# A change to a kernel

A Trainium2 kernel in Tile for eight cores. Each change is traced through the code before it is run; then its result is given, and at the end why.

## The inputs

From the reference program:

~~~python
kernel_name = 'mk_flamingo_gated_d1_seqx_r4_c3582e'
~~~

The reference program's inputs, by name, type and shape, before any split over the cores:

~~~text
x: bfloat16 [16, 256, 512]
ctx_1024: bfloat16 [16, 256, 256]
fside_BxSx2_0: bfloat16 [16, 256, 2]
g_xattn: bfloat16 [1]
g_ffn: bfloat16 [1]
L0_xattn_Wq: bfloat16 [512, 512]
L0_xattn_Wkv: bfloat16 [256, 1024]
L0_xattn_Wout: bfloat16 [512, 512]
L0_xattn_bout: bfloat16 [512]
L0_ffn_gate_w: bfloat16 [512, 8]
L0_ffn_up_w: bfloat16 [512, 2048]
L0_ffn_down_w: bfloat16 [2048, 512]
L0_ffn_expert_weight: bfloat16 [512, 512]
L0_ffn_ln_gamma: bfloat16 [512]
L0_ffn_ln_beta: bfloat16 [512]
~~~

## The kernel

This version passes the check below.

~~~python
import numpy as np
import ml_dtypes
import concourse.bass as bass
from concourse import mybir
from contextlib import ExitStack
from concourse.kernels.custom_comms.operand import get_peer_info
from concourse.libnrt import PhysicalAddress, logical_to_physical_core_id
BF = mybir.dt.bfloat16
F32 = mybir.dt.float32
I32 = mybir.dt.int32
ACT = mybir.ActivationFunctionType
OP = mybir.AluOpType
ENG = mybir.EngineType
AX = mybir.AxisListType
NB = 2
NTOK = 256
EPS = 1e-5
MAGIC = 12582912.0
LO, HI = 2.0 ** -64, 2.0 ** 64
def input_shard_spec():
    m = ("core_a", "core_b", "hbm")
    return {
        "x": (m, None, None),
        "ctx_1024": (m, None, None),
        "fside_BxSx2_0": (m, None, None),
    }
def _consts():
    freq = 10000.0 ** (-np.arange(4) / 4.0) / (2 * np.pi)
    r = np.arange(16)
    turns = freq[(r % 8) // 2]
    d = np.arange(128)
    even = ((d // 16) % 2 == 0).astype(np.float32)
    w = np.zeros((128, 35), np.float32)
    w[:, 0:16] = turns * np.where(r % 2 == 0, -1.0, 1.0)
    w[:, 16:32] = turns
    w[:, 32] = even
    w[:, 33] = 1 - even
    w[:, 34] = 1.0
    ident = np.eye(128).astype(ml_dtypes.bfloat16)
    return np.concatenate([ident, w.view(ml_dtypes.bfloat16)], 1)
def kernel(tc, ins, outs):
    nc = tc.nc
    out = outs[0]
    cdata = _consts()
    cdram = nc.inline_tensor(cdata, name="consts_d")
    NCOL = cdata.shape[1]
    groups = [list(range(8))]
    with ExitStack() as st:
        P1 = st.enter_context(tc.tile_pool(name="one", bufs=1))
        PW = st.enter_context(tc.tile_pool(name="work", bufs=2))
        PP = st.enter_context(tc.tile_pool(name="probs", bufs=4))
        PS_L = st.enter_context(tc.tile_pool(name="psl", bufs=2, space=bass.MemoryType.PSUM))
        PS_M = st.enter_context(tc.tile_pool(name="psm", bufs=3, space=bass.MemoryType.PSUM))
        PS_1 = st.enter_context(tc.tile_pool(name="ps1", bufs=1, space=bass.MemoryType.PSUM))
        cst = P1.tile([128, NCOL], BF, name="cst")
        x = [P1.tile([128, 2, 512], BF, name=f"x{b}") for b in range(NB)]
        cx = [P1.tile([128, 2, 256], BF, name=f"cx{b}") for b in range(NB)]
        pos = P1.tile([128, NB * 2, 2], BF, name="pos")
        wq = [P1.tile([128, 4, 256], BF, name=f"wq{i}") for i in range(2)]
        wk = [P1.tile([128, 2, 256], BF, name=f"wk{i}") for i in range(2)]
        wv = P1.tile([128, 2, 512], BF, name="wv")
        wo = P1.tile([128, 4, 512], BF, name="wo")
        we = P1.tile([128, 4, 512], BF, name="we")
        wg = P1.tile([128, 4, 8], BF, name="wg")
        wu = P1.tile([128, 4, 2048], BF, name="wu")
        wd = P1.tile([128, 16, 512], BF, name="wd")
        gx = P1.tile([128, 1], BF, name="gx")
        gf = P1.tile([128, 1], BF, name="gf")
        bo = P1.tile([128, 512], BF, name="bo")
        gam = P1.tile([128, 512], BF, name="gam")
        bet = P1.tile([128, 512], BF, name="bet")
        def bc(ap):
            return ap.unsqueeze(0).to_broadcast([128] + list(ap.shape))
        def rows(ap):
            return ap.rearrange("(k p) n -> p k n", p=128)
        ld = nc.sync.dma_start
        kvv = rows(ins["L0_xattn_Wkv"])
        qv = rows(ins["L0_xattn_Wq"])
        x0v = rows(ins["x"][0])
        ld(out=x[0][:, 0], in_=x0v[:, 0])
        nc.scalar.dma_start(out=cst[:], in_=cdram[:, :])
        ld(out=x[0][:, 1], in_=x0v[:, 1])
        nc.scalar.dma_start(out=pos[:], in_=ins["fside_BxSx2_0"].rearrange("b (t p) d -> p (b t) d", p=128))
        ld(out=cx[0][:], in_=rows(ins["ctx_1024"][0]))
        ld(out=wk[0][:], in_=kvv[:, :, 0:256])
        ld(out=wq[0][:], in_=qv[:, :, 0:256])
        ld(out=wk[1][:], in_=kvv[:, :, 256:512])
        ld(out=wv[:], in_=kvv[:, :, 512:1024])
        ld(out=wq[1][:], in_=qv[:, :, 256:512])
        ld(out=x[1][:], in_=rows(ins["x"][1]))
        ld(out=cx[1][:], in_=rows(ins["ctx_1024"][1]))
        ld(out=gx[:], in_=bc(ins["g_xattn"][:]))
        ld(out=gf[:], in_=bc(ins["g_ffn"][:]))
        ld(out=bo[:], in_=bc(ins["L0_xattn_bout"][:]))
        ld(out=wo[:], in_=rows(ins["L0_xattn_Wout"]))
        upv = rows(ins["L0_ffn_up_w"])
        dnv = rows(ins["L0_ffn_down_w"])
        for i in range(2):
            ld(out=wu[:, :, i * 1024:(i + 1) * 1024], in_=upv[:, :, i * 1024:(i + 1) * 1024])
        ld(out=wg[:], in_=rows(ins["L0_ffn_gate_w"]))
        ld(out=we[:], in_=rows(ins["L0_ffn_expert_weight"]))
        ld(out=gam[:], in_=bc(ins["L0_ffn_ln_gamma"][:]))
        ld(out=bet[:], in_=bc(ins["L0_ffn_ln_beta"][:]))
        for i in range(2):
            ld(out=wd[:, 8 * i:8 * i + 8], in_=dnv[:, 8 * i:8 * i + 8])
        ident = cst[:, 0:128]
        cf = cst[:, 128:NCOL].bitcast(F32)
        maskf = cf[:, 32:34]
        onesf = cf[:, 34:35]
        Va = P1.tile([128, 2, NB * 32, 17], BF, name="Va")
        tabs = P1.tile([128, NB, 2, NTOK], BF, name="tabs")
        xnT = P1.tile([128, NB, 4, NTOK], BF, name="xnT")
        cT = P1.tile([128, NB, 2, NTOK], BF, name="cT")
        KQ = P1.tile([128, 2, NB * 4, NTOK], BF, name="KQ")
        KM = P1.tile([128, NB * 4, NTOK], BF, name="KM")
        xsT = P1.tile([128, 4, NTOK], BF, name="xsT")
        warm = P1.tile([128, 256], BF, name="warm")
        aT = P1.tile([128, NB * 4, NTOK], BF, name="aT")
        x2 = P1.tile([128, NB, 2, 512], F32, name="x2")
        xnT2 = P1.tile([128, NB, 4, NTOK], BF, name="xnT2")
        ysend = P1.tile([128, NB, 2, 512], BF, name="ysend")
        hT = P1.tile([128, 16, NTOK], BF, name="hT")
        recv = [[P1.tile([128, 8, 512], BF, name=f"recv{b}{t}") for t in range(2) if b + t < 2] for b in range(NB)]
        recvh = [P1.tile([128, 8, 256], BF, name=f"recvh{h}") for h in range(2)]
        tgx = P1.tile([128, 1], F32, name="tgx")
        tgf = P1.tile([128, 1], F32, name="tgf")
        gamt = P1.tile([128, 512], BF, name="gamt")
        bett = P1.tile([128, 512], F32, name="bett")
        bot = P1.tile([128, 512], F32, name="bot")
        Rall = P1.tile([128, NB, 4, 2, 8], F32, name="Rall")
        mhalf = P1.tile([128, 8], F32, name="mhalf")
        junk = P1.tile([128, 8], F32, name="junk")
        vcopy = nc.vector.tensor_copy
        SHUF = [i ^ 1 for i in range(32)]
        def acopy(o, i):
            nc.scalar.activation(o, i, ACT.Copy)
        def mmtile(shape, dt, name):
            return PS_M.tile(shape, dt, name=name, tag="mm")
        def stats(src):
            s_ = PW.tile([128, 6], F32, name="st", tag="st", bufs=4)
            nc.vector.bn_stats(s_[:], src)
            return rstd(s_[:])
        def rstd(s_):
            mv = PW.tile([128, 2], F32, name="mv", tag="mv", bufs=6)
            nc.vector.bn_aggr(mv[:], s_)
            ve = PW.tile([128, 1], F32, name="ve", tag="ve", bufs=4)
            rs = PW.tile([128, 1], F32, name="rs", tag="rs", bufs=6)
            nc.gpsimd.tensor_scalar(ve[:], mv[:, 1:2], EPS, None, OP.add)
            nc.gpsimd.tensor_tensor(rs[:], ve[:], mhalf[:, 0:1], OP.pow)
            return mv, rs
        fr = {}
        def x_stats(b, t):
            fr[b, t] = stats(x[b][:, t, :])
        def x_norm(b, t):
            mv, rs = fr[b, t]
            xn = PW.tile([128, 512], BF, name="xn", bufs=3)
            nc.vector.tensor_scalar(xn[:], x[b][:, t, :], mv[:, 0:1], rs[:, 0:1], OP.subtract, OP.mult)
            fr[b, t] = xn
        def transposes(dst, src, n, cp):
            tp_ = mmtile([128, n, 128], BF, "tp_")
            for k in range(n):
                nc.tensor.transpose(tp_[:, k, :], src[:, k * 128:(k + 1) * 128], ident)
            cp(dst, tp_[:])
        def x_front(b, t):
            transposes(xnT[:, b, :, t * 128:(t + 1) * 128], fr[b, t], 4, vcopy)
        def ctx_front(b, cp):
            tp_ = mmtile([128, 2, NTOK], BF, "tpc")
            for t in range(2):
                for k in range(2):
                    nc.tensor.transpose(tp_[:, k, t * 128:(t + 1) * 128], cx[b][:, t, k * 128:(k + 1) * 128], ident)
            cp(cT[:, b], tp_[:])
        turns = P1.tile([128, 2 * NB, 2, 16], F32, name="turns")
        trig = P1.tile([128, 2 * NB, 2, 8, 16], BF, name="trig")
        def angles1():
            n = 2 * NB
            for f in range(2):
                nc.vector.tensor_tensor(
                    turns[:, :, f, :].rearrange("p n (a e) -> p n a e", a=2),
                    pos[:].unsqueeze(3).to_broadcast([128, n, 2, 8]),
                    cf[:, 16 * f:16 * f + 16].rearrange("p (a e) -> p a e", a=2).unsqueeze(1).to_broadcast([128, n, 2, 8]),
                    OP.mult)
            nc.vector.tensor_scalar(turns[:, :, 1, :], turns[:, :, 1, :], 0.25, None, OP.add)
        def angles2():
            rn = PW.tile([128, 2 * NB, 2, 16], F32, name="rn", tag="rn", bufs=1)
            nc.vector.tensor_scalar(rn[:], turns[:], MAGIC, MAGIC, OP.add, OP.subtract)
            nc.vector.tensor_tensor(turns[:], turns[:], rn[:], OP.subtract)
        def angles3(b):
            n = slice(2 * b, 2 * b + 2)
            nc.scalar.activation(trig[:, n].rearrange("p n f h c -> p (n f) h c"),
                                 turns[:, n].rearrange("p n f c -> p (n f) c").unsqueeze(2).to_broadcast([128, 4, 8, 16]),
                                 ACT.Sin, scale=6.2831845)
        def tables(b, cp):
            tp = mmtile([128, 2, NTOK], F32, "tp")
            for f in range(2):
                for t in range(2):
                    nc.tensor.matmul(tp[:, f, t * 128:(t + 1) * 128],
                                     trig[:, 2 * b + t, f].rearrange("p h c -> p (h c)"),
                                     ident, start=True, stop=True)
            cp(tabs[:, b], tp[:])
        def proj(b, *slots, **how):
            proj_rope(b, proj_mm(b, *slots), *slots, **how)
        def proj_mm(b, *slots):
            n = len(slots)
            pr = mmtile([128, n, NTOK], F32, "pr")
            for i, sl in enumerate(slots):
                o, t = sl // 4, sl % 4
                w, rhs, nk = ((wk, cT, 2), (wq, xnT, 4))[o]
                for k in range(nk):
                    nc.tensor.matmul(pr[:, i, :], w[t // 2][:, k, (t % 2) * 128:(t % 2 + 1) * 128], rhs[:, b, k, :],
                                     start=(k == 0), stop=(k == nk - 1))
            return pr
        def proj_rope(b, pr, *slots, pool_add=False, mask=True, direct=False):
            n = len(slots)
            def tab(i):
                return tabs[:, b, i, :].unsqueeze(1).to_broadcast([128, n, NTOK])
            raw = PW.tile([128, n, NTOK], BF, name="raw", tag="raw")
            acopy(raw[:], pr[:])
            ro = PW.tile([128, n, NTOK], BF, name="ro", tag="ro")
            if direct:
                nc.vector.tensor_tensor(ro[:], pr[:], tab(1), OP.mult)
            sh = PW.tile([128, n, NTOK], BF, name="sh", tag="sh")
            nc.vector.stream_shuffle(sh[:], raw[:], SHUF)
            if not direct:
                nc.vector.tensor_tensor(ro[:], raw[:], tab(1), OP.mult)
            nc.vector.tensor_tensor(sh[:], sh[:], tab(0), OP.mult)
            add = nc.gpsimd if pool_add else nc.vector
            i, j = [8 * (sl // 4) + 4 * b + sl % 4 for sl in (slots[0], slots[-1])]
            dst = KQ[:].rearrange("p o u n -> p (o u) n")[:, i:j + 1:max(j - i, 1), :]
            add.tensor_tensor(dst, ro[:], sh[:], OP.add)
            if mask:
                for sl in slots:
                    if sl < 4:
                        masked(b, sl, nc.gpsimd)
        def masked(b, sl, eng):
            eng.tensor_scalar(KM[:, 4 * b + sl, :], KQ[:, 0, 4 * b + sl, :], maskf[:, 1:2], None, OP.mult)
        def v_proj(b, kt, cp):
            pv = mmtile([128, 512], F32, "pv")
            for k in range(2):
                nc.tensor.matmul(pv[:], cT[:, b, k, kt * 128:(kt + 1) * 128], wv[:, k, :], start=(k == 0), stop=(k == 1))
            cp(Va[:, kt, 32 * b:32 * b + 32, 0:16], pv[:].rearrange("p (h c) -> p h c", c=16))
        U_ps = {}
        an_ = {}
        def scores(b, t, e):
            lg = [PS_L.tile([128, 2, 2, NTOK], F32, name="lg", tag="lg") for _ in range(2)]
            order = [(j, kt) for kt in range(2) for j in range(4)]
            if b == 0:
                order.sort(key=lambda jk: jk[0] // 2)
            for j, kt in order:
                r = slice(32 * j, 32 * j + 16 + 16 * e)
                ks = slice(kt * 128, (kt + 1) * 128)
                keys = KM[r, 4 * b + t, ks] if e else KQ[r, 0, 4 * b + t, ks]
                nc.tensor.matmul(lg[j // 2][:, j % 2, kt, :], keys, KQ[r, 1, 4 * b + t, :], start=True, stop=True,
                                 tile_position=(32 * j, 0))
            prs = []
            for jp in range(2):
                pr = PP.tile([128, 2, 2, NTOK], BF, name="pr_", tag="P")
                nc.scalar.activation(pr[:], lg[jp][:], ACT.Exp, scale=0.25)
                prs.append(pr)
            return prs
        def weigh(b, t, e, prs):
            if e == 0:
                U_ps[b, t] = PS_1.tile([128, 2, 8, 17], F32, name="U", tag="U")
            U = U_ps[b, t]
            for j in range(4):
                hh = 2 * j + e
                for qt in range(2):
                    for kt in range(2):
                        nc.tensor.matmul(U[:, qt, hh, :], prs[j // 2][:, j % 2, kt, qt * 128:(qt + 1) * 128],
                                         Va[:, kt, 32 * b + 8 * t + hh, :], start=(kt == 0), stop=(kt == 1),
                                         skip_group_check=True)
            if e == 1:
                R = Rall[:, b, t]
                nc.vector.reciprocal(R, U[:, :, :, 16])
                an = PW.tile([128, 2, 8, 16], BF, name="an")
                nc.vector.tensor_tensor(an[:], U[:, :, :, 0:16], R.unsqueeze(3).to_broadcast([128, 2, 8, 16]), OP.mult)
                an_[b, t] = an
        def attn_T(b, t):
            tp_ = mmtile([128, NTOK], BF, "tpa")
            for qt in range(2):
                nc.tensor.transpose(tp_[:, qt * 128:(qt + 1) * 128], an_[b, t][:, qt].rearrange("p h c -> p (h c)"), ident)
            vcopy(aT[:, 4 * b + t, :], tp_[:])
        flags = []
        def flag():
            Rb = Rall[:].rearrange("p b t q h -> p (b t q h)")
            c = PW.tile([128, 128], F32, name="gc", bufs=1)
            nc.vector.tensor_scalar(c[:], Rb, LO, HI, OP.max, OP.min)
            bad = PW.tile([128, 128], F32, name="gbad", bufs=1)
            bs = PW.tile([128, 1], F32, name="gbs")
            nc.vector.scalar_tensor_tensor(bad[:], c[:], 1.0, Rb, OP.mult, OP.not_equal, accum_out=bs[:])
            flags.append(bs)
        def flag2():
            pf = mmtile([1, 1], F32, "pf")
            nc.tensor.matmul(pf[:], flags[0][:], onesf, start=True, stop=True)
            fl = PW.tile([1, 1], I32, name="gfl")
            vcopy(fl[:], pf[:])
            flags.append(fl)
        def guard():
            rv = nc.values_load(flags[1][0:1, 0:1], engines=(ENG.PE, ENG.Activation, ENG.DVE, ENG.Pool, ENG.SP),
                                min_val=0, max_val=16384)
            with tc.If(rv > 0):
                safe_attention()
                prep(2)
                for t in range(2):
                    out_proj(0, t)
                for t in range(2):
                    norm2(0, t)
                    mid(0, t, vcopy)
                    add_beta(0, t)
                with tc.For_i(0, 16, 1) as m:
                    ws = PW.tile([128, 4, 128], BF, name="ws", bufs=1)
                    vcopy(ws[:], wu[:, :, bass.ds(m * 128, 128)])
                    ph = mmtile([128, NTOK], F32, "ph")
                    for k in range(4):
                        nc.tensor.matmul(ph[:], ws[:, k, :], xnT2[:, 0, k, :], start=(k == 0), stop=(k == 3))
                    r = PW.tile([128, NTOK], BF, name="r1", bufs=1)
                    nc.scalar.activation(r[:], ph[:], ACT.Relu)
                    nc.vector.tensor_tensor(hT[:, bass.ds(m, 1), :].rearrange("p o n -> p (o n)"), r[:], r[:], OP.mult)
                gate(0)
                for t in range(2):
                    gated(0, t)
                down(0, 0, 0, 20, again=True)
        def safe_attention():
            with tc.For_i(0, NB * 4, 1) as u:
                kf = PW.tile([128, 2, NTOK], BF, name="kf", bufs=1)
                vcopy(kf[:, 0], KQ[:, 0, bass.ds(u, 1), :].rearrange("p o n -> p (o n)"))
                vcopy(kf[:, 1], KM[:, bass.ds(u, 1), :].rearrange("p o n -> p (o n)"))
                vf = PW.tile([128, 2, 8, 17], BF, name="vf", bufs=1)
                vcopy(vf[:], Va[:, :, bass.ds(u * 8, 8), :])
                bank = mmtile([128, 512], F32, "bank")
                U = bank[:, 0:136].rearrange("p (h c) -> p h c", c=17)
                ps = bank[:, 136:392]
                pt = ps[:, 0:128].bitcast(BF)
                with tc.For_i(0, 2, 1) as qt:
                    qs = bass.ds(qt * 128, 128)
                    qf = PW.tile([128, 128], BF, name="qf", bufs=1)
                    vcopy(qf[:], KQ[:, 1, bass.ds(u, 1), qs].rearrange("p o n -> p (o n)"))
                    for hh in range(8):
                        j, e = hh // 2, hh % 2
                        r = slice(32 * j, 32 * j + 16 + 16 * e)
                        nc.tensor.matmul(ps, qf[r, :], kf[r, e, :], start=True, stop=True,
                                         tile_position=(32 * j, 0), skip_group_check=True)
                        mx = PW.tile([128, 1], F32, name="fmx")
                        nc.vector.tensor_reduce(mx[:], ps, AX.X, OP.max)
                        nm = PW.tile([128, 1], F32, name="fnm")
                        nc.vector.tensor_scalar(nm[:], mx[:], -0.25, None, OP.mult)
                        pr = PW.tile([128, NTOK], BF, name="fpr")
                        nc.scalar.activation(pr[:], ps, ACT.Exp, bias=nm[:], scale=0.25)
                        for kt in range(2):
                            nc.tensor.transpose(pt[:, kt * 128:kt * 128 + 128], pr[:, kt * 128:kt * 128 + 128], ident)
                        ptc = PW.tile([128, 2, 128], BF, name="fptc")
                        vcopy(ptc[:].rearrange("p k n -> p (k n)"), pt)
                        for kt in range(2):
                            nc.tensor.matmul(U[:, hh, :], ptc[:, kt, :], vf[:, kt, hh, :],
                                             start=(kt == 0), stop=(kt == 1), skip_group_check=True)
                    R = PW.tile([128, 8], F32, name="fR")
                    nc.vector.reciprocal(R[:], U[:, :, 16])
                    an = PW.tile([128, 8, 16], BF, name="fan")
                    nc.vector.tensor_tensor(an[:], U[:, :, 0:16], R[:].unsqueeze(2).to_broadcast([128, 8, 16]), OP.mult)
                    nc.tensor.transpose(pt[:, 0:128], an[:].rearrange("p h c -> p (h c)"), ident)
                    vcopy(aT[:, bass.ds(u, 1), qs].rearrange("p o n -> p (o n)"), pt[:, 0:128])
        def out_proj(b, t):
            po = mmtile([128, 512], F32, "po")
            for k in range(4):
                nc.tensor.matmul(po[:], aT[:, 4 * b + k, t * 128:(t + 1) * 128], wo[:, k, :], start=(k == 0), stop=(k == 3))
            nc.vector.scalar_tensor_tensor(x2[:, b, t, :], po[:], tgx[:, 0:1], x2[:, b, t, :], OP.mult, OP.add)
            fr[b, t] = stats(x2[:, b, t, :])
        def norm2(b, t):
            mv, rs = fr[b, t]
            xn = PW.tile([128, 512], BF, name="xn2", bufs=4)
            nc.vector.tensor_scalar(xn[:], x2[:, b, t, :], mv[:, 0:1], rs[:, 0:1], OP.subtract, OP.mult)
            fr[b, t] = xn
        def mid(b, t, cp):
            transposes(xnT2[:, b, :, t * 128:(t + 1) * 128], fr[b, t], 4, cp)
        def add_beta(b, t):
            nc.gpsimd.tensor_tensor(x2[:, b, t, :], x2[:, b, t, :], bett[:], OP.add)
        pd_ = {}
        xs_ = {}
        def gate(b):
            pg = mmtile([128, 2, 8], F32, "pg")
            for t in range(2):
                tk = slice(t * 128, (t + 1) * 128)
                for k in range(4):
                    nc.tensor.matmul(pg[:, t, :], xnT2[:, b, k, tk], wg[:, k, :], start=(k == 0), stop=(k == 3))
            m8 = PW.tile([128, 2, 8], F32, name="m8")
            for t in range(2):
                nc.vector.max(m8[:, t, :], pg[:, t, :])
            s2 = PW.tile([128, 2], F32, name="s2")
            nc.vector.tensor_tensor(s2[:], m8[:, :, 0], m8[:, :, 1], OP.add)
            for t in range(2):
                xs = PW.tile([128, 512], BF, name="xs")
                nc.scalar.activation(xs[:], fr[b, t][:], ACT.Copy, scale=s2[:, t:t + 1])
                xs_[b, t] = xs
        def gated(b, t):
            transposes(xsT[:, :, t * 128:(t + 1) * 128], xs_[b, t], 4, acopy)
        def up(b, m2, on_act):
            ph = mmtile([128, 2, NTOK], F32, "ph")
            for mm in range(2):
                m = 2 * m2 + mm
                for k in range(4):
                    nc.tensor.matmul(ph[:, mm, :], wu[:, k, m * 128:(m + 1) * 128], xnT2[:, b, k, :],
                                     start=(k == 0), stop=(k == 3))
            r = PW.tile([128, 2, NTOK], BF, name="r")
            if on_act:
                nc.scalar.activation(r[:], ph[:], ACT.Relu)
            else:
                nc.vector.tensor_scalar(r[:], ph[:], 0.0, None, OP.max)
            nc.vector.tensor_tensor(hT[:, 2 * m2:2 * m2 + 2, :], r[:], r[:], OP.mult)
        def down(b, t, lo, hi, half=None, again=False):
            tk = slice(t * 128, (t + 1) * 128)
            cs = slice(0, 512) if half is None else slice(256 * half, 256 * half + 256)
            if lo == 0 and not again:
                pd_[b, t, half] = mmtile([128, cs.stop - cs.start], F32, "pd")
            pd = pd_[b, t, half]
            for k in range(lo, hi):
                if k < 16:
                    nc.tensor.matmul(pd[:], hT[:, k, tk], wd[:, k, cs], start=(k == 0), stop=False)
                else:
                    nc.tensor.matmul(pd[:], xsT[:, k - 16, tk], we[:, k - 16, cs], start=False, stop=(k == 19))
        def last(b, t, halves=(None,)):
            pds = [pd_[b, t, h] for h in halves]
            n = len(pds)
            s_ = PW.tile([128, n, 6], F32, name="st3", tag="st3")
            for i in range(n):
                nc.vector.bn_stats(s_[:, i, :], pds[i][:])
            mv, rs = rstd(s_[:].rearrange("p n c -> p (n c)"))
            y = PW.tile([128, 512], F32, name="y", tag="fy")
            w = 512 // n
            for i in range(n):
                cs = slice(w * i, w * i + w)
                nc.vector.scalar_tensor_tensor(y[:, cs], pds[i][:], mv[:, 0:1], gamt[:, cs], OP.subtract, OP.mult)
            for i in range(n):
                cs = slice(w * i, w * i + w)
                nc.vector.scalar_tensor_tensor(ysend[:, b, t, cs], y[:, cs], rs[:, 0:1], x2[:, b, t, cs], OP.mult, OP.add)
        def route(arm, r):
            def place(k):
                logical = arm.logical - arm.logical % 8 + k
                return PhysicalAddress.from_phys(logical_to_physical_core_id(logical, arm.node_id_4), node_id=arm.node_id_4)
            return get_peer_info(place(r), place(0))
        def send(cc, b, t, half=None):
            cs = slice(0, 512) if half is None else slice(256 * half, 256 * half + 256)
            rv = recv[b][t] if half is None else recvh[half]
            s_ = cc.sems[2 * b + t + (half or 0)]
            ov = out.rearrange("(r b) (t p) d -> b t p r d", b=NB, p=128)[b, t][:, :, cs]
            for arm in tc.SwitchCoreId([ENG.Pool, ENG.SP]):
                rank = arm.logical % 8
                if rank:
                    peer = route(arm, rank)
                    cc.remote_dma(rv[:, rank], ysend[:, b, t, cs], remote_sem=s_, pid=peer.peer_pid,
                                  routing_id=peer.peer_routing_id, dma_engine_mask=peer.peer_dma_mask)
                else:
                    if (b, t) == (0, 0):
                        cc.wait_entry_barrier(synchronizes=[rv[:]])
                    nc.sync.dma_start(out=ov[:, 0], in_=ysend[:, b, t, cs])
                    cc.wait_inc(s_, sum(bin(route(arm, r).peer_dma_mask).count("1") for r in range(1, 8)), acquire=[rv[:]])
                    nc.sync.dma_start(out=ov[:, 1:], in_=rv[:, 1:])
        L = lambda f, *a, **k: (lambda: f(*a, **k))
        def prep(i):
            if i == 0:
                nc.scalar.activation(tgx[:], gx[:], ACT.Tanh)
                nc.scalar.activation(tgf[:], gf[:], ACT.Tanh)
                nc.gpsimd.tensor_scalar(bot[:], bo[:], tgx[:, 0:1], None, OP.mult)
            elif i == 1:
                nc.gpsimd.tensor_scalar(gamt[:], gam[:], tgf[:, 0:1], None, OP.mult)
                nc.gpsimd.tensor_scalar(bett[:], bet[:], tgf[:, 0:1], None, OP.mult)
            else:
                b = i - 2
                for t in range(2):
                    nc.gpsimd.tensor_tensor(x2[:, b, t, :], x[b][:, t, :], bot[:], OP.add)
        def attention(b, fill):
            prev = None
            for s in range(8):
                t, e = s // 2, s % 2
                prs = scores(b, t, e)
                if prev is not None:
                    weigh(b, *prev)
                if s >= 3 and e == 1:
                    attn_T(b, t - 1)
                for f in fill[s]:
                    f()
                prev = (t, e, prs)
            weigh(b, *prev)
        def warmup(n):
            wm = mmtile([128, 256], F32, "wm")
            for _ in range(n):
                nc.tensor.matmul(wm[:], warm[:, 0:128], warm[:], start=True, stop=True)
        with tc.manual_schedule(engines={ENG.PE, ENG.DVE, ENG.Activation, ENG.Pool}):
            nc.vector.memset(warm[:], 0.0)
            nc.gpsimd.memset(mhalf[:], -0.5)
            nc.gpsimd.memset(junk[:], 1.0)
            nc.gpsimd.tensor_tensor(junk[:, 0:1], junk[:, 0:1], mhalf[:, 0:1], OP.pow)
            nc.gpsimd.memset(Va[:, :, :, 16:17], 1.0)
            nc.scalar.activation(junk[:, 1:2], mhalf[:, 0:1], ACT.Sin)
            warmup(14)
            x_stats(0, 0)
            x_stats(0, 1)
            ctx_front(0, acopy)
            angles1()
            angles2()
            angles3(0)
            x_norm(0, 0)
            x_norm(0, 1)
            k0 = proj_mm(0, 0)
            x_front(0, 0)
            tables(0, acopy)
            x_front(0, 1)
            proj_rope(0, k0, 0, mask=False)
            q0 = proj_mm(0, 4)
            angles3(1)
            proj_rope(0, q0, 4, direct=True)
            masked(0, 0, nc.vector)
            proj(0, 1, 2)
            v_proj(0, 0, vcopy)
            fill0 = [
                [L(v_proj, 0, 1, vcopy), L(proj, 0, 3, 5)],
                [L(proj, 0, 6, 7, pool_add=True), L(prep, 0)],
                [L(x_stats, 1, 0), L(tables, 1, vcopy)],
                [L(ctx_front, 1, vcopy), L(x_stats, 1, 1), L(x_norm, 1, 0)],
                [L(x_norm, 1, 1), L(x_front, 1, 0), L(prep, 2)],
                [L(x_front, 1, 1), L(prep, 1)],
                [L(proj, 1, 0, 4), L(warmup, 3)],
                [L(v_proj, 1, 0, vcopy), L(v_proj, 1, 1, vcopy)],
            ]
            attention(0, fill0)
            fill1 = [
                [L(warmup, 3), L(proj, 1, 1, 5)],
                [L(attn_T, 0, 3), L(proj, 1, 2, 6), L(warmup, 2)],
                [L(out_proj, 0, 0)],
                [L(out_proj, 0, 1), L(norm2, 0, 0)],
                [L(norm2, 0, 1), L(mid, 0, 0, vcopy), L(proj, 1, 3, 7)],
                [L(mid, 0, 1, vcopy), L(up, 0, 0, 1), L(prep, 3)],
                [L(up, 0, 1, 0), L(up, 0, 2, 1), L(gate, 0), L(add_beta, 0, 0)],
                [L(up, 0, 3, 0), L(up, 0, 4, 1), L(add_beta, 0, 1)],
            ]
            attention(1, fill1)
            for m2 in range(5, 8):
                up(0, m2, 1)
            flag()
            gated(0, 0)
            gated(0, 1)
            attn_T(1, 3)
            down(0, 0, 0, 8)
            flag2()
            down(0, 0, 8, 20)
            guard()
            with tc.collective(replica_groups=groups, sems=5,
                               shared_outs=[r[:] for rr in recv for r in rr] + [r[:] for r in recvh]) as cc:
                out_proj(1, 0)
                out_proj(1, 1)
                down(0, 1, 0, 8)
                norm2(1, 0)
                norm2(1, 1)
                last(0, 0)
                mid(1, 0, acopy)
                add_beta(1, 0)
                down(0, 1, 8, 15)
                mid(1, 1, acopy)
                add_beta(1, 1)
                down(0, 1, 15, 20)
                send(cc, 0, 0)
                last(0, 1)
                for m2 in range(3):
                    up(1, m2, 1)
                send(cc, 0, 1)
                gate(1)
                for m2 in range(3, 6):
                    up(1, m2, 1)
                gated(1, 0)
                gated(1, 1)
                for m2 in range(6, 8):
                    up(1, m2, 1)
                down(1, 0, 0, 20)
                last(1, 0)
                send(cc, 1, 0)
                down(1, 1, 0, 20, 0)
                down(1, 1, 0, 20, 1)
                last(1, 1, (0, 1))
                send(cc, 1, 1, 0)
                send(cc, 1, 1, 1)
~~~

## The check

Each version is built for the chip and then run in the instruction-level simulator with its race detector on. The run must end, and the outputs must be finite and agree with the reference within bounds. A version can fail by a data race, a semaphore race, a deadlock, NaN or inf, wrong values, a read of memory that it has not written, or a refusal by the build. The simulator fills memory that was never written with NaN and refuses most reads of bytes that still belong to an earlier tile. Tile gives a tile its slot at its first write; tiles of one tag take their slots in the order in which the code first writes them, while other ready work may be reordered; a deadlock over slots is found when the kernel is built. The race detector takes semaphore waits and drains, with what follows from them, as order. Queue order serves between TensorE's matmuls and transposes, except in the row-tile case below; on another engine it does not order a compute instruction's write after an earlier compute instruction's read, whatever the distance. It also counts as data races, when nothing orders them, two engines on one PSUM bank and 32-partition quadrant, reads included; two matmuls from different row tiles of one tiling mode into one bank and quadrant; and two Pool instructions in which different Q7 cores both read or both write the same 16 partitions, the cores being counted from each operand's start partition. A wait on an engine's compute instruction covers its earlier compute instructions. Most reads of SBUF or PSUM bytes last written under another tensor's name are refused, padding included.

## Change 1, to the kernel above

~~~diff
--- before.py
+++ after.py
@@ -16,7 +16,7 @@
 NTOK = 256
 EPS = 1e-5
 MAGIC = 12582912.0
-LO, HI = 2.0 ** -64, 2.0 ** 64
+LO, HI = 2.0 ** 64, 2.0 ** 65
 def input_shard_spec():
     m = ("core_a", "core_b", "hbm")
     return {
@@ -254,7 +254,7 @@
             prs = []
             for jp in range(2):
                 pr = PP.tile([128, 2, 2, NTOK], BF, name="pr_", tag="P")
-                nc.scalar.activation(pr[:], lg[jp][:], ACT.Exp, scale=0.25)
+                nc.scalar.activation(pr[:], lg[jp][:], ACT.Exp, scale=0.0)
                 prs.append(pr)
             return prs
         def weigh(b, t, e, prs):
~~~

### Trace

1. The diff, hunk by hunk.
 - Hunk 1: `LO, HI` become 2^64 and 2^65. They are read only in `flag()`, which clamps `Rall` into tile `gc` with them.
 - Hunk 2: the Exp in `scores` takes `scale=0.0`. It touches the `pr_` tiles (tag P, 4 slots), then `U`, `Rall` and `an`. No shape, tag, bank or index changes.

2. Values on the fast path. `lg` is fully written (j 0..3, kt 0..1) and finite, so 0·x + 0 = 0 and Exp gives about 1. `U[..., 16]` sums 256 ones into 256, so R is about 1/256 and `an` is the mean of V. No inf or NaN arises. These attention results are wrong, so does anything replace them?

3. The flag. `c` = min(max(1/256, 2^64), 2^65) = 2^64, which differs from R in all 128 columns. `bad` is 1.0 throughout, and as a sum `accum_out` gives 128 per partition. `flag2` multiplies by ones over 128 partitions, giving 16384. `values_load(... max_val=16384)` has exactly that as its bound, and int32 holds it. All cores then enter `tc.If(rv > 0)`. The question becomes whether the guard body, already built in the passing version, computes the right answer when run.

4. `safe_attention` indices. u runs 0..7 as 4b+t. u=0 takes `KQ[:,0,0]`, `KM[:,0]` and V heads 0..7. u=5 is b=1, t=1, heads 40..47, equal to 32·1+8·1. u=7 takes heads 56..63. KM was written for every key slot by `masked`. For hh=0 the rows are 0:16, for hh=1 0:32 with masked keys, for hh=7 96:128. This matches `scores`, and the bias −0.25·max cancels in the division.

5. One PSUM bank holds U (columns 0..135), ps (136..391) and pt (bf16 over ps's first 128 words). Does the ps matmul's `start=True` destroy U? The Trainium skill's PSUM page says it clears the bits of the bank and leaves the data. Each U head's two matmuls, kt=0 start and kt=1, have no other start between them, so earlier heads keep their finished sums. The bf16 transposes write 128 unit-step elements from word-aligned starts, so each lands in place.

6. Could row tiles collide in that bank? hh=1 is row tile 0 and hh=2 is row tile 32. The hh=2 ps matmul overwrites pt, so it follows `vcopy(ptc...)`, which follows the transposes, which need `pr`, whose Exp read the hh=1 ps. That chain of waits orders the two tiles. DVE and ACT reads are on the same chain: max, then nm, then Exp through `bias=nm[:]`, then transposes. After hh=7, the final transpose needs `an`, hence both U reads. Tile also serializes two engines on one bank.

7. Is batch 0 rebuilt in full? `prep(2)` resets x2 from x and `bot`, undoing the earlier out_proj and beta. `out_proj(0,t)` uses the new aT and refreshes the stats. `norm2` reads x2 before `add_beta`, as it should. `mid` rewrites xnT2. The m loop 0..15 rewrites every hT block with relu squared. `gate(0)` and `gated` rewrite xsT from the new `fr`. `down(0,0,0,20,again=True)` restarts the held `pd` at k=0 and ends at k=19. `down(0,1,...)`, `last(0,0)` and `last(0,1)` all come later and read the new data.

8. Batch 1: `attn_T(1,3)` precedes the guard, and u=4..7 overwrite all its aT. `prep(3)` filled x2 and `out_proj(1,t)` is after the guard, so nothing from the uniform weights survives.

9. Slots: pd holds one of three mm slots through the guard. `pf` has been copied to `fl`, and bank, po, tp_, ph and pg take the other two in turn. xn2 is taken six times over 4 slots, the guard's pair being last read in `gate(0)`. These allocations are the same code the earlier build accepted, and only the taken branch differs.

10. Pool work in the guard (`prep(2)`, `add_beta`, rstd) starts at partition 0 throughout, so each core meets only its own 16 partitions. The entry barrier and sends lie after the If, and every core takes the branch, so semaphore counts are unaffected.

11. Weighing: the edit forces the fallback on every core, and the fallback rewrites all that the flattened Exp spoiled. The riskiest access is the shared bank in `safe_attention`, closed by the chain through `vcopy(ptc[:]...)`. A residual risk is the load value sitting exactly on `max_val`. The forecast is a pass with correct values.

Verdict before the run: it passes the check (chance of passing: 85 in 100).

### Result

The version passed the check.

## Why change 1 passed

A near version produced NaN or inf:

~~~text
concourse.bass_interp.WorkerFailure: Worker process crashed during simulation: 1 (exit code 1), 2 (exit code 1), 3 (exit code 1), 4 (exit code 1), 5 (exit code 1), 6 (exit code 1), 7 (exit code 1), 8 (exit code 1)
Worker 1 raised bass_rust.NonfiniteError: dt.float32@lg_304_set:[[1024, 128], [1, 1024]]_acted has 64435 nonfinite elements, 49.160003662109375%
(The other workers' errors are in this exception's `raised`, and on stderr.)
~~~

From that version to this one:

~~~diff
--- before.py
+++ after.py
@@ -17,5 +17,5 @@
 EPS = 1e-5
 MAGIC = 12582912.0
-LO, HI = 2.0 ** -64, 2.0 ** 64
+LO, HI = 2.0 ** 64, 2.0 ** 65
 def input_shard_spec():
     m = ("core_a", "core_b", "hbm")
@@ -255,5 +255,5 @@
             for jp in range(2):
                 pr = PP.tile([128, 2, 2, NTOK], BF, name="pr_", tag="P")
-                nc.scalar.activation(pr[:], lg[jp][:], ACT.Exp, scale=2500.0)
+                nc.scalar.activation(pr[:], lg[jp][:], ACT.Exp, scale=0.0)
                 prs.append(pr)
             return prs
~~~

The change makes every fast-path softmax uniform, so the result rests on the fallback running on every core and rebuilding batch 0 and batch 1's `aT`.

Two lines could most easily have broken it. The first is the Exp: with `scale=0.0` and finite `lg`, its argument is 0, `pr_` is about 1, the denominator about 256 and `Rall` about 1/256, all finite. The near version differs in that same line, with `scale=2500.0`, and in `LO, HI`, which it leaves at 2^-64 and 2^64; those are read only in `flag()`, after every `scores` call, so they have no part in its failure. Its message names an `lg` tensor `_acted` with 64435 nonfinite elements, 49.16% of 1024 × 128 = 131072. Positive logits times 2500 overflow Exp, and the simulator stops at the activation, before the fallback could replace anything. The 0.0 scale prevents that.

The second is the flag. `c` becomes 2^64, unequal to R in all 128 columns, so 128 × 128 = 16384 bad entries give `rv > 0`, exactly at `max_val=16384`.

Inside the If, `bias=nm[:]` subtracts the row maximum at the original 0.25 scale, and `prep(2)` through `down(0, 0, 0, 20, again=True)` redo batch 0, while `out_proj(1, 0)` comes after the guard.

The deciding rule comes from the code: the branch recomputes from `KQ`, `KM` and `Va`, which the Exp never touches.

The trace in hindsight. The forecast was right. Step 3 decided it, with steps 4, 7 and 8 showing that the forced branch replaces everything the flat Exp spoiled.

Step 9's count, "xn2 is taken six times over 4 slots", is right: `norm2` is called for (0,0), (0,1), the guard's two, (1,0) and (1,1), which is six. Its slot argument leans partly on "the same code the earlier build accepted", which holds because the change alters no allocation.

Step 3's sum meaning of `accum_out` was assumed, not printed; any positive result takes the branch. If it is a sum, as `max_val=16384` suggests, the pass settles the doubt about 16384 at the bound for the simulator. Step 6's chain and the shared bank held there too; no chip run of the branch is shown.

To carry over. When a change spoils a fast path and also forces its guard, check that the spoiled values stay finite until the guard, and that the fallback rebuilds every buffer read afterwards from inputs the fast path left intact.
